# A change to a kernel

A Trainium2 kernel in raw Bass. Each change is traced through the code before it is run; then its result is given, and at the end why.

## The inputs

From the reference program:

~~~python
kernel_name = 'mk_flamingo_gated_d2_seqx_r8_c0b0f7'
~~~

The reference program's inputs, by name, type and shape:

~~~text
x: float32 [64, 64, 256]
ctx_512: float32 [64, 64, 64]
g_xattn: float32 [2]
g_ffn: float32 [2]
L0_ffn_gate_w: float32 [64, 256]
L0_ffn_gu_w: float32 [64, 128, 256]
L0_ffn_dp_w: float32 [64, 256, 64]
L0_ffn_sh_gate_w: float32 [64, 256]
L0_ffn_sh_up_w: float32 [64, 256]
L0_ffn_sh_down_w: float32 [256, 64]
L0_ffn_sh_gate1_w: float32 [1, 256]
L1_xattn_Wc: float32 [256, 256]
L1_xattn_bc: float32 [256]
L1_ffn_w_fc: float32 [1024, 256]
L1_ffn_w_proj: float32 [256, 1024]
~~~

## The kernel

This version passes the check below. Parts that the changes do not touch are left out, as marked.

~~~python
import numpy as np
import concourse.bass as bass
from concourse import mybir
ALU = mybir.AluOpType
ACT = mybir.ActivationFunctionType
AX = mybir.AxisListType
F32 = mybir.dt.float32
F16 = mybir.dt.float16
BF16 = mybir.dt.bfloat16
I32 = mybir.dt.int32
RMAX = bass.bass_isa.ReduceOp.max
P = 128
B, S, H = 64, 64, 256
# ... lines 14 to 21 left out
KT = H // P
FF = 1024
NF = FF // P
PW = KT * 2 * P + H
SMW = 4 * 64
EW = 3 * H
SW = KT * P + H
EX1 = E + 1
XW = 2 * H
NHALF = 2
HT = NT // NHALF
HTOK = HT * P
TILES = 192
GT = 4
NG = TILES // GT
# ... lines 37 to 52 left out
NKD = 8
# ... lines 54 to 96 left out
def tile_columns():
    at, out = 0, {}
    for name, width in (("tix", TILES), ("t128", TILES), ("thr", HT), ("ebase", 1)):
# ... lines 100 to 102 left out
def tile_table():
# ... lines 104 to 110 left out
    put("thr", np.arange(HT)[None, :] * P)
# ... lines 112 to 124 left out
def inside(t):
    return not known(t) or 0 <= t < NT
def past(t, n):
    return not known(t) or t >= n
def sweep(eng, step, last):
    for t in range(-3, 4):
        step(t, t % NKD)
    with eng.Fori(4, NT - 2 * NKD + 5, NKD) as t:
        for q in range(NKD):
            step(t + q, (4 + q) % NKD)
    for t in range(NT - 4, last + 1):
        step(t, t % NKD)
# ... lines 137 to 149 left out
def flamingo_block(nc, x_in, ctx, ctxT, gates, consts, wpairs, wsmall, wshdown, wc_in, bc_in, wfc_in, wproj_in, out):
    sb = lambda name, shape, dt=F32: nc.alloc_sbuf_tensor(name, shape, dt)
    sem = nc.alloc_semaphore
    cols, CW = const_columns()
    x = sb("x", [P, NT, H])
# ... lines 155 to 158 left out
    KDS = sb("KDS", [P, 2 * NKD, 2 * S])
    KD = [KDS[:, 2 * n:2 * n + 2, :] for n in range(NKD)]
    gate = sb("gate", [P, 4])
    tg = sb("tg", [P, 4])
# ... lines 163 to 197 left out
    ON = [carve([H]) for _ in range(2)]
    ont_at = used[0]
    stage = [(carve([2 * KT, 2, I]), carve([2, H])) for _ in range(2)]
    used[0] = ont_at
    ONT = [carve([KT, P]) for _ in range(2)]
    XD = [carve([H]) for _ in range(2)]
# ... lines 204 to 214 left out
    XN = [carve([H]) for _ in range(2)]
# ... lines 216 to 237 left out
    shared = carve([H])
    cnt, ntw, endc, offc = (carve([NHALF]) for _ in range(4))
    GTC, ntf, ntf128, padf, AT = carve([NHALF, HT]), carve([NHALF], F16), carve([NHALF], F16), carve([NHALF], F16), carve([NHALF, TILES], F16)
# ... lines 241 to 250 left out
    YS = [carve([GT, H]) for _ in range(2)]
# ... lines 252 to 257 left out
    ys = [nc.dram_tensor(f"ys{h}", (YROWS, H), F32, kind="Internal").ap() for h in range(NHALF)]
# ... lines 259 to 262 left out
    YO = [carve([2 * H]) for _ in range(2)]
# ... lines 264 to 268 left out
    WP = fr[:, 10240:10240 + NF * H]
# ... lines 270 to 273 left out
    SLOTS = [[last_kb] + [kept[:, n * 8 * H:(n + 1) * 8 * H] for n in range(2)],
             [last_kb] + [fr[:, 18432 + n * 8 * H:18432 + (n + 1) * 8 * H] for n in range(2)]]
# ... lines 276 to 278 left out
    WP8 = hb[:, 10240:10240 + NF * H].rearrange("p (f h) -> p f h", f=NF)
    H8 = [hb[:, 12288 + 4096 * n:12288 + 4096 * (n + 1)].rearrange("p (f t) -> p f t", f=NF) for n in range(2)]
    bank8 = nc.alloc_psum_tensor("bank", [P, 8 * 512], F32)
    bank = [bank8[:, n * 512:(n + 1) * 512] for n in range(8)]
# ... lines 283 to 289 left out
    yb = [[bank[4 + 2 * j + m].rearrange("p (q h) -> p q h", q=2) for m in range(2)] for j in range(2)]
# ... lines 291 to 317 left out
    names = ("t1_ready", "q_ready", "bias_in", "vd_set", "vd_ready", "k16_ready", "mx_ready", "mx_done", "t2_ready", "q2_ready",
             "sc_ready", "ex_ready", "pv_ready", "pvs_ready", "ot_ready", "rc_done", "on_ready",
             "ont_ready", "onts_ready", "y_ready", "x_done")
    later = ("bias_in", "ont_ready", "onts_ready", "y_ready")
# ... lines 322 to 328 left out
    def tile_x(t):
        return x[:, bass.ds(t, 1), :].rearrange("p a h -> p (a h)") if not known(t) else x[:, t, :]
# ... lines 331 to 343 left out
    TOP = ("copy", "top", "negated", "replaced", "mask", "sum")
    INNER_STEPS = ("gate", "product", "low", "gain")
    PLACE = ("weighted", "position", "first8", "index")
    def top_at(step, t):
        return len(TOP) * t + TOP.index(step) + 1
    def inner_at(step, t):
        return len(INNER_STEPS) * t + INNER_STEPS.index(step) + 1
    def place_at(step, t):
        return len(PLACE) * t + PLACE.index(step) + 1
    mnames = ("xd", "gu", "sl", "in", "ih", "ih2", "il", "dn", "ye", "ya", "ix", "key", "key8", "wt8", "wt", "cb", "w8")
    M = {n: sem("m_" + n) for n in mnames}
    NGG = NHALF * NG
    fnames = ("tp_ready", "xf_ready", "am_done", "amx", "ams", "abs_ready", "c_done", "sx_ready", "u_done", "x8_ready",
              "wam", "was", "wabs", "wc_done", "wu_done", "w8_ready", "hm_done",
              "hr", "fs", "h_ready", "r_ready", "hs_ready", "hc_done", "hu_done", "h8_ready", "y_ready", "y_done")
    F = {n: sem("f_" + n) for n in fnames}
    with nc.Block() as block:
        def kd_done(t, q, layer):
            nk = LAYERS[layer][0]
            each = 16 * nk // NKD
            before = 0 if layer == 0 else 16 * LAYERS[0][0] * NT // NKD
            return before + each * (t + NKD - q) if known(t) else t * each + (before + each * (NKD - q))
        FILLS = 16 * NHALF * (NPAIR - 1)
        IX_DONE = NHALF + NT + 1
        ADDS = 9
        def got_all(eng, tile):
            for i in range(NSENT):
                eng.wait_ge(got[i], sent_count(i, tile + 1))
        @block.sync
        def _(sp):
# ... lines 374 to 377 left out
            def own_rows(layer):
# ... lines 379 to 381 left out
                for n in range(nk // 2):
                    at = slice(n * rp + 2 * d, n * rp + 2 * d + 2)
                    sp.dma_start(KDS[at], consts[at, a:a + 2 * S].unsqueeze(1).to_broadcast([2, 2 * NKD, 2 * S])).then_inc(d_own, 16)
# ... lines 385 to 400 left out
            def pair(n, dst, done):
                sp.dma_start(dst[0].rearrange("p m e i -> p (m e i)"), wpairs[:, bass.ds(n, 1), 0:KT * 2 * P].rearrange("p a w -> p (a w)")).then_inc(done, 16)
                for half in range(2):
                    sp.dma_start(dst[1][half * I:(half + 1) * I], wpairs[:, bass.ds(n, 1), KT * 2 * P:PW].rearrange("(e i) a w -> i e (a w)", e=2)).then_inc(done, 16)
# ... lines 405 to 426 left out
            sp.wait_ge(A[0]["x_done"], NT)
# ... lines 428 to 435 left out
            for i in range(NSENT):
                sp.wait_ge(sent[i], sent_count(i, HT))
# ... lines 438 to 441 left out
            def rows(g):
                h, a = g // NG, g % NG * GT
                _, v = nc.values_load_multi_w_load_instructions(TAB[0:1, h, 1, a:a + GT], engines=[sp.engine], min_val=0, max_val=XROWS - P,
                                                                skip_runtime_bounds_check_because="the table's rows all lie inside")
                return v
            def fetch(g):
                v = rows(g)
                for q in range(GT):
                    if g >= 2 and q % 2 == 0:
                        sp.wait_ge(R_["tp"], NT + 2 * (g - 2) + q // 2 + 1)
                    sp.dma_start(RAW[g % 2][:, q, :], xs[g // NG][bass.ds(v[q], P), :]).then_inc(d_xr[g % 4], 16)
            def store(g):
                sp.wait_ge(M["ye"], g + 1)
                sp.wait_ge(M["ya"], g + 1)
                a = g % NG * GT * P
                sp.dma_start(ys[g // NG][a:a + GT * P, :].rearrange("(q p) h -> p q h", p=P), YS[g % 2]).then_inc(d_ys[g % 2], 16)
            for g in range(3):
                fetch(g)
            for g in range(NGG + 1):
                if g + 3 == NG:
                    for i in range(NSENT):
                        sp.wait_ge(sent[i], sent_count(i, NT))
                if g + 3 < NGG:
# ... lines 465 to 467 left out
                if g == NG:
# ... lines 469 to 472 left out
                if g == NGG - 1:
                    sp.wait_ge(M["cb"], ADDS * HT)
                    for part in range(2):
                        again(part)
            sp.wait_ge(M["dn"], NGG)
            sp.wait_ge(M["ye"], NGG)
            sp.wait_ge(M["ya"], NGG)
            for i in range(2):
                sp.wait_ge(d_ys[i], 16 * NGG // 2)
# ... lines 482 to 484 left out
            sp.dma_start(bc, bc_in.rearrange("(a d) -> a d", a=1).to_broadcast([P, H])).then_inc(d_late, 16)
            for t in range(2, NT // 4):
                keys(t, 1)
            with sp.Fori(0, NCH) as c:
                for i in range(2):
                    sp.wait_ge(F["y_done"], 2 * c + i + 1)
                    stand_alone(sp, side_s)
                    sp.dma_start(ov[:, bass.ds(c * TPC + 2 * i, 2), :], YO[i].rearrange("p (a h) -> p a h", h=H)).then_inc(stored[i], 16)
# ... lines 493 to 495 left out
        def _(pool):
# ... lines 497 to 500 left out
            def rstd(t, j, layer):
                n, l = STAT_BASE[layer] + t + 1, LNS[layer]
                pool.wait_ge(l["mv"], n)
                pool.tensor_tensor(ve[:, j, :], mv[:, j, 1:2], epsilon[:, :], ALU.add).then_inc(l["ve"], 1)
                pool.wait_ge(l["ve"], n)
                pool.tensor_tensor(rs[:, j, :], ve[:, j, :], neghalf[:, :], ALU.pow).then_inc(l["rs"], 1)
            def deviations(t, j):
# ... lines 508 to 515 left out
                pool.tensor_tensor(ve[:, at, :], mv[:, at, 1:2], epsilon[:, :].unsqueeze(1).to_broadcast([P, k, 1]), ALU.add).then_inc(ve2, 1)
                pool.wait_ge(ve2, n)
                pool.tensor_tensor(rs[:, at, :], ve[:, at, :], neghalf[:, :].unsqueeze(1).to_broadcast([P, k, 1]), ALU.pow).then_inc(rs2, 1)
            def attention(layer, a):
# ... lines 520 to 524 left out
                else:
                    pool.wait_ge(M["ye"], NGG)
                    pool.wait_ge(M["ya"], NGG)
# ... lines 528 to 536 left out
                def step(t, q):
                    j = q % 2
                    if layer == 0 and inside(t - 1):
                        pool.wait_ge(whi_done, 2 * t)
                        stand_alone(pool, side_v)
                        pool.tensor_tensor(gu_view(t - 1, SW), stage[1 - j][0].rearrange("p m e i -> p e m i"), gu_view(t - 1, 0), ALU.subtract).then_inc(wlo_done, 1)
                    if layer == 0 and inside(t + 3):
                        rstd(t + 3, 1 - j, 0)
                    if layer == 1 and (inside(t + 4) or inside(t - 3)):
                        deviations(t, j)
                    if layer == 1 and inside(t):
                        pool.wait_ge(LNA["out"], STAT_BASE[2] + t + 1)
                        pool.tensor_tensor(tile_x(t), tile_x(t), bcg, ALU.add).then_inc(a["bias_in"], 1)
                    if layer == 0 and inside(t + 1):
                        if known(t) and t in (-1, 2):
                            pool.wait_ge(d_ctx[t > 0], 32)
                        if past(t, 1):
                            pool.wait_ge(a["pv_ready"], t)
                            stand_alone(pool, side_v)
                        pool.tensor_tensor(VD[1 - j].rearrange("p b (n h w) -> p (b n) h w", h=2, w=P // nk)[:, :, :, 0:d],
                                           V[:, bass.ds((t + 1) * 2, 2), :].rearrange("p b (n h d) -> p (b n) h d", h=2, d=d),
                                           ones[:, 0:2].unsqueeze(1).unsqueeze(3).to_broadcast([P, 2 * npair, 2, d]), ALU.mult).then_inc(a["vd_ready"], 1)
                    if layer == 0 and inside(t - 1):
                        pool.wait_ge(wlo_done, 2 * t - 1)
                        stand_alone(pool, side_v)
                        pool.wait_ge(a["vd_ready"], min(t + 2, NT) if known(t) else t + 2)
                        stand_alone(pool, side_v)
                        pool.tensor_tensor(RW[I:P, bass.ds(2 * t - 2, 2), KT * P:SW], stage[1 - j][1][I:P],
                                           RW[I:P, bass.ds(2 * t - 2, 2), KT * P:SW], ALU.subtract).then_inc(wlo_done, 1)
                        pool.wait_ge(wlo_done, 2 * t)
                        stand_alone(pool, side_v)
                if layer == 0:
                    sweep(pool, step, LAST[layer])
                else:
# ... lines 571 to 584 stand in the diff
                    pool.wait_ge(got[n % NSENT], 16 * (n // NSENT))
                if k == 0 and t >= NSLOT:
                    pool.wait_ge(M["cb"], ADDS * (t - NSLOT + 1))
                pool.indirect_dma_start(SLOTS[t // HT][t % NSLOT][:, k * H:(k + 1) * H], None, ys[t // HT],
                                        bass.IndirectOffsetOnAxis(ap=idx[:, t, k:k + 1], axis=0)).then_inc(got[n % NSENT], 16)
            attention(0, A[0])
            pool.wait_ge(A[0]["x_done"], NT)
            for t in range(0, NT, LNB):
                n, l = STAT_BASE[1] + t + LNB, LNS[1]
                pool.wait_ge(l["mv"], n)
                pool.tensor_tensor(ver[:, t:t + LNB, :], mvr[:, t:t + LNB, 1:2], epsilon[:, :].unsqueeze(1).to_broadcast([P, LNB, 1]), ALU.add).then_inc(l["ve"], LNB)
                pool.wait_ge(l["ve"], n)
                pool.tensor_tensor(rsr[:, t:t + LNB, :], ver[:, t:t + LNB, :], neghalf[:, :].unsqueeze(1).to_broadcast([P, LNB, 1]), ALU.pow).then_inc(l["rs"], LNB)
            for t in range(NT):
                pool.wait_ge(R_["lo"], t + 1)
                pool.wait_ge(R_["place"], place_at("index", t))
                for n in range(t * 8, t * 8 + 8):
                    if n >= NSENT:
                        pool.wait_ge(sent[n % NSENT], 16 * (n // NSENT))
                    pool.indirect_dma_start(xs[t // HT], bass.IndirectOffsetOnAxis(ap=at_row[:, t, n % 8:n % 8 + 1], axis=0), ROW[t % NROW], None).then_inc(sent[n % NSENT], 16)
# ... lines 605 to 609 left out
            for i in range(2):
                pool.wait_ge(d_ys[i], 16 * NG // 2)
            for n in range(8 * HT):
                gather(n)
            for i in range(2):
                pool.wait_ge(d_ys[i], 16 * NGG // 2)
# ... lines 616 to 618 left out
            def rounded_x(c, j):
# ... lines 620 to 623 left out
                pool.tensor_tensor(UX[j], UX[j], CX[j], ALU.add).then_inc(F["u_done"], 1)
# ... lines 625 to 631 left out
        def _(act):
# ... lines 633 to 639 left out
            act.activation(tg[:, :], gate[:, :], ACT.Tanh).then_inc(tanh_done, 1)
            def attention(layer, a):
# ... lines 642 to 650 left out
                def step(t, q):
                    j = q % 2
                    if inside(t):
                        for n in range(npair // 2):
                            exps(t, j, n)
                    if inside(t + 2):
                        act.wait_ge(a["t1_ready"], t + 3)
                        act.copy(Q1[j], bank[0].rearrange("p (g s) -> p g s", g=G)).then_inc(a["q_ready"], 1)
                    if inside(t):
                        for n in range(npair // 2, npair):
                            exps(t, j, n)
                    if inside(t - 1):
                        act.wait_ge(a["pv_ready"], t)
                        act.copy(PVS.rearrange("p g (b s) -> p g b s", b=2),
                                 bank[1].rearrange("p (b g s) -> p g b s", b=2, g=G)).then_inc(a["pvs_ready"], 1)
                    if inside(t + 1):
                        act.wait_ge(a["t2_ready"], t + 2)
                        act.copy(Q2[1 - j], bank[0].rearrange("p (g s) -> p g s", g=G)).then_inc(a["q2_ready"], 1)
                    if layer == 1 and inside(t - 2):
                        act.wait_ge(a["ont_ready"], t - 1)
                        act.copy(ONT[j], bank[6][:, 0:H].rearrange("p (k t) -> p k t", k=KT)).then_inc(a["onts_ready"], 1)
                    if layer == 0 and inside(t):
                        if known(t) and t < 2:
                            act.wait_ge(d_stage[t], 48)
                        else:
                            act.wait_ge(d_w, 48 * (t - 1))
                        act.copy(gu_view(t, 0), stage[j][0].rearrange("p m e i -> p e m i")).then_inc(whi_done, 1)
                        act.copy(RW[:, bass.ds(2 * t, 2), KT * P:SW], stage[j][1]).then_inc(whi_done, 1)
                    if layer == 1 and known(t) and t == 3:
                        act.wait_ge(d_ctx[1], 64)
                    if layer == 1 and inside(t + 1):
                        for half in range(2):
                            act.copy(value_blocks(layer, 1 - j, half), value_rows(layer, t + 1, half)).then_inc(a["vd_ready"], 1)
                    if layer == 1 and inside(t - 4):
                        act.wait_ge(F["tp_ready"], t - 3)
                        act.copy(XF[:, :, bass.ds((t - 4) * P, P)], bank[7][:, 0:H].rearrange("p (k t) -> p k t", k=KT)).then_inc(F["xf_ready"], 1)
                    if layer == 1 and known(t) and 0 <= t < 4:
                        weight_magnitudes(t)
                sweep(act, step, LAST[layer])
            attention(0, A[0])
            act.wait_ge(A[0]["x_done"], NT)
            act.wait_ge(d_route, 16 * 5)
            act.copy(RCST[:, 0:RCW], rcf).then_inc(R_["base"], 1)
            act.copy(RW[:, E, 0:KT * P].rearrange("p (k w) -> p k w", k=KT), smf[:, :, E:E + 2 * I]).then_inc(R_["split"], 1)
            act.copy(RW[:, E, KT * P:SW], shared).then_inc(R_["split"], 1)
            def high(t):
# ... lines 697 to 700 left out
                act.copy(ROW[t % NROW][:, 0:H], XN[t % 2]).then_inc(R_["hi"], 1)
            def turned(t):
# ... lines 703 to 706 left out
                act.copy(XT[t % 2], tpb[t % 2]).then_inc(R_["xt"], 1)
# ... lines 708 to 719 left out
            def shared_high(t):
# ... lines 721 to 723 left out
                act.copy(SIH[0:I], SIN[0:I]).then_inc(R_["sih"], 1)
# ... lines 725 to 734 left out
            def turned_rows(g):
                act.wait_ge(R_["tp"], NT + 2 * g + 1)
                if g >= 2:
                    act.wait_ge(M["gu"], (g - 2) * GT + 2)
                act.copy(XTP[g % 2][:, 0:2], tpm[0]).then_inc(R_["xt"], 1)
            turned_rows(0)
            for g in range(NGG + 1):
                j = g % 2
                if g + 1 < NGG:
                    turned_rows(g + 1)
                if g < NGG:
                    act.wait_ge(M["gu"], (g + 1) * GT)
                    if g >= 2:
                        act.wait_ge(M["in"], g - 1)
                    act.activation(SL[j], gub[j][0:I, :], ACT.Silu).then_inc(M["sl"], 1)
                    act.wait_ge(M["in"], g + 1)
                    if g >= 2:
                        act.wait_ge(M["dn"], g - 1)
                    act.copy(IH[j][0:I], IN[j].rearrange("p (q t) -> p q t", q=GT)).then_inc(M["ih"], 1)
                if g >= 1:
                    i = g - 1
# ... lines 756 to 762 stand in the diff
            def magnitudes(c, j):
                if past(c, 2):
                    act.wait_ge(F["x8_ready"], c - 1)
                act.activation(CX[j].rearrange("p (k t) -> p k t", k=KT), XF[:, :, bass.ds(c * CH, CH)], ACT.Abs,
                               scale=FS[:, 17:18]).then_inc(F["abs_ready"], 1)
                if past(c, 1):
                    act.activation(UX[j].rearrange("p (k t) -> p k t", k=KT), XF[:, :, bass.ds(c * CH, CH)], ACT.Copy,
                                   scale=FS[:, 11:12]).then_inc(F["sx_ready"], 1)
            tiles(act, NCH, magnitudes)
            act.wait_ge(F["fs"], 1)
            def squares(c, j):
                def square(f):
                    n = c * NF + f
                    act.wait_ge(F["r_ready"], n + 1)
                    if past(c, 1) or f >= 4:
                        act.wait_ge(F["hu_done"], n - 3)
                    act.activation(HS[f % 4], R[f % 4], ACT.Square).then_inc(F["hs_ready"], 1)
                for f in range(NF):
# ... lines 781 to 789 left out
        def _(dve):
            def stats(t, j, layer):
                n, l = STAT_BASE[layer] + t + 1, LNS[layer]
                dve.bn_stats(st[:, j, :], tile_x(t)).then_inc(l["stats"], 1)
# ... lines 794 to 801 left out
            def biggest(dst, src, done):
                dve.tensor_reduce(dst, src, AX.X, ALU.max, apply_absolute_value=True).then_inc(done, 1)
            def weight_scales(s):
# ... lines 805 to 807 left out
                elif s == 1:
# ... lines 809 to 816 left out
            def quantise(src, inv, cc, uu, n, kind):
# ... lines 818 to 820 left out
                dve.scalar_tensor_tensor(uu, src, inv, cc, ALU.mult, ALU.add).then_inc(F[kind + "u_done"], 1)
# ... lines 822 to 828 left out
            def attention(layer, a):
# ... lines 830 to 836 left out
                else:
                    dve.wait_ge(d_late, 16 * 2)
                    dve.tensor_scalar(bcg, bc, tg[:, 1:2], None, ALU.mult).then_inc(bcg_done, 1)
# ... lines 840 to 858 left out
                def query(t, j, q):
                    norm(t, j, ln, XG[q].rearrange("p g (n w) -> p g n w", n=npair)[:, :, :, 0:2 * d].rearrange("p g n (k d) -> p g n k d", d=d),
                         tile_x(t).rearrange("p (n k g d) -> p g n k d", n=npair, g=G, d=d))
# ... lines 862 to 869 left out
                def first_step(t, q):
# ... lines 871 to 876 left out
                    if inside(t + 2):
                        short_keys(t + 2, (q + 2) % NKD)
                    if inside(t + 3):
# ... lines 880 to 883 left out
                        dve.bn_stats(st[:, 1 - j, :], tile_x(t + 3)).then_inc(LNA["stats"], 1)
                    if inside(t - 2):
                        weighted(t - 2, j)
                    if inside(t + 3):
                        dve.wait_ge(LNA["stats"], t + 4)
                        stand_alone(dve, side_v)
                        dve.bn_aggr(mv[:, 1 - j, :], st[:, 1 - j, :]).then_inc(LNA["mv"], 1)
                    if inside(t + 1):
                        maxima(t + 1, (q + 1) % NXG, 2)
                        maxima(t + 1, (q + 1) % NXG, 3)
                    if inside(t - 2):
                        dve.wait_ge(a["on_ready"], t - 1)
                        dve.scalar_tensor_tensor(tile_x(t - 2), ON[j], tg[:, 0:1], tile_x(t - 2), ALU.mult, ALU.add).then_inc(a["x_done"], 1)
                    if inside(t + 3):
                        query(t + 3, 1 - j, (q + 3) % NXG)
                def second_step(t, q):
                    j = q % 2
                    if inside(t + 1):
                        maxima(t + 1, (q + 1) % NXG, 0)
                        maxima(t + 1, (q + 1) % NXG, 1)
# ... lines 904 to 909 stand in the diff
                        dve.wait_ge(rs2, t + 4)
                    if inside(t - 4):
                        if past(t, 6):
                            dve.wait_ge(F["tp_ready"], t - 5)
                        norm(t - 4, 2 + j, 3, XD[j], tile_x(t - 4))
                    if inside(t + 3):
                        query(t + 3, 1 - j, (q + 3) % NXG)
# ... lines 917 to 929 stand in the diff
                    if inside(t + 4):
                        if t + 4 >= HT:
                            dve.wait_ge(M["cb"], ADDS * (t + 5))
                        stats(t + 4, j, ln)
                if layer == 0:
                    sweep(dve, first_step, LAST[layer])
                else:
                    stats(0, 0, ln)
                    for t in range(-3, LAST[layer] + 1):
                        second_step(t, t % NKD)
                        if t < 0:
                            weight_scales((0, 1, 3)[t + 3])
                        elif t < 4:
                            weight_rounding(t)
            attention(0, A[0])
            dve.wait_ge(A[0]["x_done"], NT)
            dve.wait_ge(d_route, 16 * 5)
            dve.tensor_copy(small_h[:, :, 0:E], smf[:, :, 0:E]).then_inc(R_["small"], 1)
            dve.tensor_copy(small_h[:, :, E:E + 1], smf[:, :, E + 2 * I:E + 2 * I + 1]).then_inc(R_["small"], 1)
# ... lines 949 to 955 left out
            def normalise(t):
# ... lines 957 to 960 left out
                dve.tensor_scalar(XN[t % 2], tile_x(t), mvr[:, t, 0:1], rsr[:, t, :], ALU.subtract, ALU.mult).then_inc(l["out"], 1)
            def low(t):
                dve.wait_ge(R_["hi"], t + 1)
                dve.tensor_tensor(ROW[t % NROW][:, H:2 * H], XN[t % 2], ROW[t % NROW][:, 0:H], ALU.subtract).then_inc(R_["lo"], 1)
            def shared_inner(t):
                dve.wait_ge(R_["sth"], t + 1)
                dve.scalar_tensor_tensor(SGU[0:I], STH[0:I], 1.0, bank[6][0:I, 0:P], ALU.add, ALU.mult).then_inc(R_["inner"], 1)
# ... lines 968 to 977 left out
            def shared_gain(t):
                j = t % 2
                dve.wait_ge(R_["ex"], 2 * t + 2)
                dve.tensor_scalar(sg[j], th[j], 0.25, 0.25, ALU.mult, ALU.add).then_inc(R_["inner"], 1)
            def shared_out(t):
# ... lines 983 to 985 left out
                dve.tensor_scalar(sg[j], sg[j], tg[:, 2:3], None, ALU.mult).then_inc(R_["xadd"], 1)
                dve.wait_ge(R_["xadd"], 2 * t + 1)
                dve.scalar_tensor_tensor(tile_x(t), bank[7][:, 0:H], sg[j], tile_x(t), ALU.mult, ALU.add).then_inc(R_["xadd"], 1)
            def top(t):
# ... lines 990 to 995 left out
                dve.wait_ge(R_["top"], top_at("copy", t))
# ... lines 997 to 1009 left out
                before = rcv("base") if t % HT == 0 else SUM[j]
                dve.tensor_tensor(SUM[1 - j], before, MK[j], ALU.add).then_inc(R_["top"], 1)
            def places(t):
# ... lines 1013 to 1016 left out
                if t % HT == HT - 1:
                    dve.tensor_tensor(cnt[0:E, t // HT:t // HT + 1], bank[4 + j][0:E, E:E + 1], tcv("ebase")[0:E], ALU.subtract).then_inc(R_["cn"], 1)
                dve.scalar_tensor_tensor(P1[:, t, :], bank[4 + j][:, 0:E], 1.0, MK[j], ALU.add, ALU.mult).then_inc(R_["place"], 1)
# ... lines 1020 to 1022 left out
                dve.tensor_scalar(at_row[:, t, :], p8[j], -1.0, None, ALU.add).then_inc(R_["place"], 1)
            for t in range(NT):
                n, l = STAT_BASE[1] + t + 1, LNS[1]
                dve.bn_stats(st[:, t % 4, :], tile_x(t)).then_inc(l["stats"], 1)
# ... lines 1027 to 1046 left out
            dve.tensor_reduce(ntw[0:E], GTC[0:E], AX.X, ALU.add).then_inc(R_["table"], 1)
# ... lines 1048 to 1065 left out
            for h in range(NHALF):
                dve.scalar_tensor_tensor(RO[0:1, h, :], bank[7][0:1, h * TILES:(h + 1) * TILES], -1.0, tcv("t128")[0:1], ALU.mult, ALU.add).then_inc(R_["table"], 1)
# ... lines 1068 to 1070 left out
            dve.scalar_tensor_tensor(RO[0:1], est, float(RS), RO[0:1], ALU.mult, ALU.add).then_inc(R_["table"], 1)
            dve.wait_ge(R_["table"], 4 * NHALF + 10)
            dve.tensor_scalar(TAB[0:1, :, 1, :], RO[0:1], float(E * RS), None, ALU.min).then_inc(R_["table"], 1)
            def own_places(h):
                own = P1[:, h * HT:(h + 1) * HT, :]
                dve.scalar_tensor_tensor(own, OFF[:, h:h + 1, :].to_broadcast([P, HT, E]), float(P), own, ALU.mult, ALU.add).then_inc(M["ix"], 1)
# ... lines 1077 to 1079 left out
            def own_index():
                dve.wait_ge(M["ix"], NHALF + NT)
                dve.wait_ge(d_fill, FILLS)
                dve.tensor_scalar(idx[:, :, :], P8, -1.0, None, ALU.add).then_inc(M["ix"], 1)
            def keys_of(n):
# ... lines 1085 to 1090 left out
                dve.scalar_tensor_tensor(KA, u, 0.125, EB, ALU.mult, ALU.add).then_inc(M["key"], 1)
# ... lines 1092 to 1098 left out
                dve.scalar_tensor_tensor(KB, KB, 2.0 ** 17, EB, ALU.mult, ALU.add).then_inc(M["key"], 1)
# ... lines 1100 to 1108 left out
            def shares(n):
                step = 2 ** 23 + 2 ** 22
                if n == 0:
                    dve.wait_ge(M["key8"], NT // 2)
                    dve.tensor_scalar(flat(W8), flat(K8A), float(step), None, ALU.add).then_inc(M["wt8"], 1)
                    dve.wait_ge(M["wt8"], 1)
                    dve.tensor_scalar(flat(W8), flat(W8), float(step), None, ALU.subtract).then_inc(M["wt8"], 1)
# ... lines 1116 to 1119 left out
                if n == 2:
                    dve.wait_ge(M["wt8"], 4)
                    dve.scalar_tensor_tensor(flat(K8A), flat(K8B), 2.0 ** -17, flat(K8A), ALU.mult, ALU.add).then_inc(M["wt8"], 1)
                    dve.wait_ge(M["wt8"], 5)
                    dve.tensor_reduce(SUW, K8A, AX.X, ALU.add).then_inc(M["wt8"], 1)
                if n == 3:
                    dve.wait_ge(M["wt8"], 6)
                    dve.reciprocal(SUW, SUW).then_inc(M["wt8"], 1)
                    dve.wait_ge(M["wt8"], 7)
                    dve.tensor_scalar(SUW, SUW, tg[:, 2:3], None, ALU.mult).then_inc(M["wt8"], 1)
                    dve.wait_ge(M["wt8"], 8)
                    dve.tensor_tensor(W8, K8A, SUW.unsqueeze(2).to_broadcast([P, NT, 8]), ALU.mult).then_inc(M["wt"], 1)
            def beside(g):
                if g < NHALF:
                    own_places(g)
                elif g < NHALF + 8:
                    for t in range(4 * (g - NHALF), 4 * (g - NHALF) + 4):
                        own_first8(t)
                elif g == NHALF + 8:
                    own_index()
                elif 12 <= g < 28:
                    keys_of(g - 12)
# ... lines 1142 to 1160 stand in the diff
                    dve.wait_ge(M["gu"], (g - 1) * GT)
                dve.tensor_copy(XTP[g % 2][:, 2:4], tpm[1]).then_inc(M["xd"], 1)
            turned_rows(0)
            for j in range(2):
                dve.memset(IL[j][I:P].rearrange("p q t -> p (q t)"), 0.0).then_inc(il_zero, 1)
            for g in range(NGG + 1):
                j = g % 2
                if g + 1 < NGG:
                    turned_rows(g + 1)
                if g < NGG:
                    dve.wait_ge(M["gu"], (g + 1) * GT)
                    dve.wait_ge(M["sl"], g + 1)
                    if g >= 2:
# ... lines 1174 to 1180 stand in the diff
                        dve.wait_ge(d_ys[i % 2], 16 * (i // 2))
                    dve.tensor_copy(YS[i % 2][:, 0:2, :], yb[i % 2][0]).then_inc(M["ye"], 1)
                if g < NGG:
                    dve.wait_ge(M["ih"], g + 1)
                    if g >= 2:
                        dve.wait_ge(M["dn"], g - 1)
# ... lines 1187 to 1195 stand in the diff
            dve.wait_ge(F["am_done"], NT)
            biggest(FS[:, 0:1], AM[:, :], F["am_done"])
            dve.wait_ge(F["amx"], 3)
            dve.tensor_scalar(FS[:, 8:9], FS[:, 3:4], 1.0 / FP8_MAX, 1e-6, ALU.mult, ALU.max).then_inc(F["ams"], 1)
            dve.wait_ge(F["ams"], 1)
            dve.reciprocal(FS[:, 11:12], FS[:, 8:9]).then_inc(F["ams"], 1)
            dve.wait_ge(F["ams"], 2)
            dve.tensor_scalar(FS[:, 17:18], FS[:, 11:12], GRID, None, ALU.mult).then_inc(F["ams"], 1)
            dve.tensor_tensor(FS[:, 16:17], FS[:, 8:9], FS[:, 9:10], ALU.mult).then_inc(F["ams"], 1)
            dve.wait_ge(F["ams"], 4)
            def round_x(c, j):
                both = lambda ap: ap.rearrange("p (k t) -> p k t", k=KT)
                if past(c, 2):
                    dve.wait_ge(F["x8_ready"], c - 1)
                if known(c) and c == 0:
                    quantise(XF[:, :, 0:CH], FS[:, 11:12], both(CX[j]), both(UX[j]), c, "")
                    dve.wait_ge(F["u_done"], 1)
                    dve.tensor_tensor(X8[:, :, 0:CH], both(UX[j]), both(CX[j]), ALU.subtract).then_inc(F["x8_ready"], 1)
# ... lines 1214 to 1237 left out
            dve.tensor_scalar(FS[:, 23:24], FS[:, 15:16], tg[:, 3:4], None, ALU.mult).then_inc(F["ams"], 1)
            dve.wait_ge(F["ams"], 9)
            def rounding(c, j):
                for f in range(NF):
# ... lines 1242 to 1246 left out
                    if f == 0 and past(c, 2):
                        dve.wait_ge(F["y_ready"], (c - 1) * 2)
# ... lines 1249 to 1252 left out
            def finish(c, j):
                for i in range(2):
                    dve.wait_ge(F["y_ready"], 2 * c + i + 1)
                    if past(c, 1):
                        dve.wait_ge(stored[i], 16 * c)
                    dve.scalar_tensor_tensor(YO[i], bank[4 + 2 * j + i][:, :], FS[:, 23:24],
                                             x[:, bass.ds(c * TPC + 2 * i, 2), :].rearrange("p a h -> p (a h)"),
                                             ALU.mult, ALU.add).then_inc(F["y_done"], 1)
# ... lines 1261 to 1263 left out
        def _(pe):
            def attention(layer, a):
# ... lines 1266 to 1270 left out
                def maxima(t, j, gp):
# ... lines 1272 to 1275 left out
                    for g in range(2 * gpu):
                        for b in range(2):
                            for r in range(2):
                                rows = slice(r * 64, (r + 1) * 64)
                                last[r] = pe.matmul(bank[2 + r][b * S:(b + 1) * S, g * hk * S:(g + 1) * hk * S],
                                                    Q1[j][rows, gp * 2 * gpu + g, b * S:(b + 1) * S], K16[j][rows, b, 0:hk * S],
# ... lines 1282 to 1284 left out
                def scores(t, q):
# ... lines 1286 to 1288 left out
                    for b in range(2):
                        for n in range(npair):
                            rows = slice(n * rp, (n + 1) * rp)
                            mm = pe.matmul(bank[4 + n][:, b * 256:(b + 1) * 256], KD[q][rows, b, :], Q2[q % 2][rows, :, b * S:(b + 1) * S],
# ... lines 1293 to 1306 left out
                def step(t, q):
# ... lines 1308 to 1334 left out
                    if inside(t - 2) and layer == 1:
                        pe.wait_ge(a["on_ready"], t - 1)
                        if past(t, 3):
                            pe.wait_ge(a["x_done"], t - 2)
# ... lines 1339 to 1345 left out
                    if inside(t - 2) and layer == 1:
                        pe.wait_ge(a["onts_ready"], t - 1)
                        for k in range(KT):
                            mm = pe.matmul(bank[6][:, H:2 * H], ONT[j][:, k, :], wc[:, k, :], start=(k == 0), stop=(k == KT - 1))
                        mm.then_inc(a["y_ready"], 1)
# ... lines 1351 to 1361 left out
                sweep(pe, step, LAST[layer])
            attention(0, A[0])
            pe.wait_ge(A[0]["x_done"], NT)
# ... lines 1365 to 1372 left out
            def ranks(t):
# ... lines 1374 to 1378 left out
                mm = pe.matmul(bank[4 + j][:, 0:E], rcv("ones"), rcv("base") if t % HT == 0 else SUM[j], start=False, stop=True)
                if t % HT == HT - 1:
# ... lines 1381 to 1389 left out
            def logits(t):
# ... lines 1391 to 1393 left out
                if t >= 2:
                    pe.wait_ge(R_["top"], top_at("copy", t - 2))
# ... lines 1396 to 1403 left out
            def shared_down(t):
# ... lines 1405 to 1409 left out
                pe.matmul(bank[7][:, 0:H], SIH, w0, start=True, stop=False)
                pe.matmul(bank[7][:, 0:H], SIL[0:I], w0[0:I], start=False, stop=True).then_inc(R_["sdn"], 1)
# ... lines 1412 to 1438 left out
            def experts(g):
                h, a = g // NG, g % NG * GT
                _, v = nc.values_load_multi_w_load_instructions(TAB[0:1, h, 0, a:a + GT], engines=[pe.engine], min_val=0, max_val=E - 1,
                                                                skip_runtime_bounds_check_because="the table holds 0 to E - 1 alone")
                return v
# ... lines 1444 to 1454 left out
            def gate_up(g, q, v):
                j = g % 2
                if q == 0:
                    if g >= 2:
                        pe.wait_ge(M["in"], g - 1)
                    pe.wait_ge(R_["xt"], NT + g + 1)
                if q == 2:
                    pe.wait_ge(M["xd"], g + 1)
                wx = RW[:, bass.ds(v[q], 1), :].rearrange("p a w -> p (a w)")
                split(gub[j][:, q * P:(q + 1) * P], lambda a, w, k: wx[:, w * SW + k * P:w * SW + (k + 1) * P],
                      lambda a, w, k: XTP[j][:, q, a * KT + k, :]).then_inc(M["gu"], 1)
            def down(g, v):
                j = g % 2
                if g == 0:
                    pe.wait_ge(il_zero, 2)
                pe.wait_ge(M["il"], g + 1)
                pe.wait_ge(M["ih2"], g + 1)
                for q in range(GT):
                    if g >= 2 and q == 0:
                        pe.wait_ge(M["ye"], g - 1)
                    if g >= 2 and q == 2:
                        pe.wait_ge(M["ya"], g - 1)
                    wx = RW[:, bass.ds(v[q], 1), KT * P:SW].rearrange("p a w -> p (a w)")
                    o = yb[j][q // 2][:, q % 2, :]
# ... lines 1479 to 1496 stand in the diff
            pe.wait_ge(F["w8_ready"], 4)
            def hidden(c, f, at):
                for k in range(KT):
                    mm = pe.matmul(bank[at][:, :], WF8[:, k, f * P:(f + 1) * P], X8[:, k, bass.ds(c * CH, CH)],
                                   start=(k == 0), stop=(k == KT - 1))
                return mm
            def first_pass(c, j):
                pe.wait_ge(F["x8_ready"], c + 1)
                for f in range(NF):
                    if f % FGRP == 0 and past(c, 1):
                        pe.wait_ge(F["hm_done"], 2 * c + f // FGRP - 1)
                    mm = hidden(c, f, f)
                    if f % FGRP == FGRP - 1:
                        mm.then_inc(F["h_ready"], 1)
            def product(j, i, f):
                return pe.matmul(bank[4 + 2 * j + i // 2][:, (i % 2) * H:(i % 2 + 1) * H], H8[j][:, f, i * P:(i + 1) * P], WP8[:, f, :],
                                 start=(f == 0), stop=(f == NF - 1))
            def project(c, j):
# ... lines 1515 to 1517 left out
                for i in range(TPC):
                    for f in range(NF):
                        mm = product(j, i, f)
                    if i % 2:
                        mm.then_inc(F["y_ready"], 1)
# ... lines 1523 to 1538 left out
            for i in (1, 3):
                for f in range(NF):
                    mm = product(j, i, f)
                mm.then_inc(F["y_ready"], 1)
def kernel(**inputs):
# ... lines 1544 to 1550 left out
    dp = a["L0_ffn_dp_w"].reshape(NPAIR, 2, H, I).transpose(1, 3, 0, 2).reshape(P, NPAIR, H)
    small = np.concatenate([by_k(a["L0_ffn_gate_w"]), by_k(a["L0_ffn_sh_gate_w"]), by_k(a["L0_ffn_sh_up_w"]),
                            by_k(np.broadcast_to(a["L0_ffn_sh_gate1_w"], (E, H)))], axis=2)
    arrays = {
        "x": a["x"].reshape(B * S, H),
# ... lines 1556 to 1566 left out
        "wproj": a["L1_ffn_w_proj"].T.reshape(NF, P, H).transpose(1, 0, 2).reshape(P, NF * H),
# ... lines 1568 to 1574 left out
    out = nc.dram_tensor("out", (B * S, H), F32, kind="ExternalOutput").ap()
# ... lines 1576 to 1578 left out
    return r.results[0]["out"].reshape(B, S, H)
~~~

## The check

Each version is built for the chip and then run in the instruction-level simulator with its race detector on. The run must end, and the outputs must be finite and agree with the reference within bounds. A version can fail by a data race, a semaphore race, a deadlock, NaN or inf, wrong values, a read of memory that it has not written, or a refusal by the build. The simulator fills memory that was never written with NaN and refuses most reads of bytes that still belong to an earlier tile.

## Change 1, to the kernel above

~~~diff
--- before.py
+++ after.py
@@ -571,14 +571,16 @@
                     for t in range(-3, LAST[layer] + 1):
                         if t == -3:
                             deviations(t - 1, 0)
-                        for n in range(9 * (t + 3) // 2, min(9 * (t + 4) // 2, 8 * HT)):
+                        step(t, t % NKD)
+                        for n in range(asked(t), asked(t + 1)):
                             gather(8 * HT + n)
-                        step(t, t % NKD)
                         if t == -2:
                             pool.wait_ge(F["wam"], 2)
                             pool.partition_all_reduce(FS[:, 4:6], FS[:, 1:3], P, RMAX).then_inc(F["amx"], 1)
                         if t == NT - 1:
                             pool.partition_all_reduce(FS[:, 14:15], FS[:, 1:2], P, RMAX).then_inc(F["amx"], 1)
+            def asked(t):
+                return 8 * (t + 3) if t < 0 else min(24 + 104 * t // 23, 8 * HT)
             def gather(n):
                 t, k = n // 8, n % 8
                 if n >= NSENT:
@@ -756,7 +758,11 @@
                     act.wait_ge(M["dn"], i + 1)
                     if i >= 2:
                         act.wait_ge(d_ys[i % 2], 16 * (i // 2))
-                    act.copy(YS[i % 2][:, 2:4, :], yb[i % 2][1]).then_inc(M["ya"], 1)
+                    if i < NG:
+                        act.copy(YS[i % 2][:, 2:4, :], yb[i % 2][1]).then_inc(M["ya"], 1)
+                    else:
+                        act.copy(YS[i % 2][:, 0:2, :], yb[i % 2][0]).then_inc(M["ye"], 1)
+                        act.copy(YS[i % 2][:, 2:4, :], yb[i % 2][1]).then_inc(M["ya"], 1)
             attention(1, A[1])
             act.wait_ge(F["ams"], 4)
             act.wait_ge(F["xf_ready"], NT)
@@ -904,6 +910,10 @@
                     if inside(t - 2):
                         inverse(t - 2)
                         weighted(t - 2, j)
+                    if inside(t - 3):
+                        dve.wait_ge(a["y_ready"], t - 2)
+                        dve.wait_ge(a["bias_in"], t - 2)
+                        dve.scalar_tensor_tensor(tile_x(t - 3), bank[6][:, H:2 * H], tg[:, 1:2], tile_x(t - 3), ALU.mult, ALU.add).then_inc(a["x_done"], 1)
                     if inside(t + 2):
                         short_keys(t + 2, (q + 2) % NKD)
                     if t + 4 >= 1 and (inside(t + 3) or inside(t - 4)):
@@ -917,13 +927,8 @@
                     if inside(t - 4):
                         dve.wait_ge(LND["out"], t - 3)
                         dve.tensor_reduce(AM[:, bass.ds(t - 4, 1)], XD[j], AX.X, ALU.max, apply_absolute_value=True).then_inc(F["am_done"], 1)
-                    if inside(t - 2):
-                        dve.wait_ge(a["y_ready"], t - 1)
-                        dve.wait_ge(a["bias_in"], t - 1)
-                        dve.scalar_tensor_tensor(tile_x(t - 2), bank[6][:, H:2 * H], tg[:, 1:2], tile_x(t - 2), ALU.mult, ALU.add).then_inc(a["x_done"], 1)
-                    for i in range(HT):
-                        if t == (8 * i + 7) * 2 // 9 - 1:
-                            combine(HT + i)
+                    for m in range(*(min(max((t + 2 + z) * 91 // 18, 0), ADDS * HT) for z in range(2))):
+                        combine(HT + m // ADDS, m % ADDS)
                     if inside(t - 3):
                         dve.wait_ge(a["x_done"], t - 2)
                         stats(t - 3, 3 - j, 3)
@@ -1142,19 +1147,21 @@
                     keys_first8(g - 12)
                 elif 28 <= g < 32:
                     shares(g - 28)
-            def combine(t):
+            def combine(t, n):
                 w = (W8 if t < HT else W8L)[:, t, :]
                 rows = SLOTS[t // HT][t % NSLOT].rearrange("p (k h) -> p k h", k=8)
                 done = ADDS * t
-                got_all(dve, t)
-                dve.tensor_scalar(rows[:, 0, :], rows[:, 0, :], w[:, 0:1], None, ALU.mult).then_inc(M["cb"], 1)
-                for k in range(1, 8):
-                    if k >= 2:
-                        dve.wait_ge(M["cb"], done + k - 1)
-                    acc = tile_x(t) if k % 2 else rows[:, 0, :]
-                    dve.scalar_tensor_tensor(acc, rows[:, k, :], w[:, k:k + 1], acc, ALU.mult, ALU.add).then_inc(M["cb"], 1)
-                dve.wait_ge(M["cb"], done + 8)
-                dve.tensor_tensor(tile_x(t), tile_x(t), rows[:, 0, :], ALU.add).then_inc(M["cb"], 1)
+                if n == 0:
+                    got_all(dve, t)
+                    dve.tensor_scalar(rows[:, 0, :], rows[:, 0, :], w[:, 0:1], None, ALU.mult).then_inc(M["cb"], 1)
+                elif n < 8:
+                    if n >= 2:
+                        dve.wait_ge(M["cb"], done + n - 1)
+                    acc = tile_x(t) if n % 2 else rows[:, 0, :]
+                    dve.scalar_tensor_tensor(acc, rows[:, n, :], w[:, n:n + 1], acc, ALU.mult, ALU.add).then_inc(M["cb"], 1)
+                else:
+                    dve.wait_ge(M["cb"], done + 8)
+                    dve.tensor_tensor(tile_x(t), tile_x(t), rows[:, 0, :], ALU.add).then_inc(M["cb"], 1)
             def turned_rows(g):
                 dve.wait_ge(R_["tp"], NT + 2 * g + 2)
                 if g >= 2:
@@ -1174,7 +1181,7 @@
                         dve.wait_ge(M["ih"], g - 1)
                         dve.wait_ge(M["il"], g - 1)
                     dve.tensor_tensor(IN[j], gub[j][I:P, :], SL[j], ALU.mult).then_inc(M["in"], 1)
-                if g >= 1:
+                if 1 <= g <= NG:
                     i = g - 1
                     dve.wait_ge(M["dn"], i + 1)
                     if i >= 2:
@@ -1187,9 +1194,8 @@
                     dve.tensor_copy(IH[j][I:P], IH[j][0:I]).then_inc(M["ih2"], 1)
                     dve.tensor_tensor(IL[j][0:I], IN[j].rearrange("p (q t) -> p q t", q=GT), IH[j][0:I], ALU.subtract).then_inc(M["il"], 1)
                 beside(g)
-                for t in range(HT):
-                    if g == NG + 6 + 5 * t // 2:
-                        combine(t)
+                for m in range(*(min(max((g - NG - 6 + z) * 7 // 2, 0), ADDS * HT) for z in range(2))):
+                    combine(m // ADDS, m % ADDS)
             dve.wait_ge(M["dn"], NGG)
             dve.tensor_copy(W8L, W8).then_inc(M["w8"], 1)
             attention(1, A[1])
@@ -1479,18 +1485,20 @@
                     pe.matmul(o, IH[j][:, q, :], wx, start=True, stop=False)
                     mm = pe.matmul(o, IL[j][:, q, :], wx, start=False, stop=True)
                 mm.then_inc(M["dn"], 1)
-            held = [None, None]
+            held = [None, None, None]
+            held[0] = experts(0)
             for q in range(GT):
                 turn_rows(0, q)
             for g in range(NGG + 1):
                 if g < NGG:
-                    held[g % 2] = experts(g)
                     for q in range(GT):
-                        gate_up(g, q, held[g % 2])
+                        gate_up(g, q, held[g % 3])
                         if g + 1 < NGG:
                             turn_rows(g + 1, q)
+                if g + 1 < NGG:
+                    held[(g + 1) % 3] = experts(g + 1)
                 if g >= 1:
-                    down(g - 1, held[(g - 1) % 2])
+                    down(g - 1, held[(g - 1) % 3])
             pe.wait_ge(M["ye"], NGG)
             pe.wait_ge(M["ya"], NGG)
             attention(1, A[1])
~~~

### Trace

1. Hunks in order.
 - Pool, layer 1: the second-half gathers move behind `step(t, ...)`, and their pace becomes `asked(t)`. Touches `SLOTS[1]`, `got`, `M["cb"]`.
 - ACT, expert loop: for `i >= NG` it also copies `yb[i % 2][0]` to `YS[i % 2][:, 0:2]` and increments `M["ye"]`.
 - DVE `second_step`: the residual add moves from tile t-2 late in the step to tile t-3 after `weighted`. Touches bank 6, `x_done`.
 - DVE: `combine` in layer 1 is spread as single instructions at rate 91/18.
 - DVE: `combine(t, n)` becomes one of nine instructions.
 - DVE, expert loop: its `ye` copy ends at g = NG, and combines run at rate 7/2.
 - PE: `experts(g + 1)` is loaded before `down(g - 1)`, with three `held` entries.

2. Constants. B·S/P gives NT = 32, so HT = 16; NG = 48, NGG = 96, ADDS = 9. `SLOTS` has three entries per half. NSLOT is not printed and is taken as 3.

3. `asked`: -3→0, -2→8, -1→16, 0→24, 1→28, 2→33, 23→128. It is continuous and stops at 128, so each of the 128 gathers is asked once. `def asked` stands before `attention(0, A[0])` is called, so the name exists.

4. Layer 1 combine counts after step t are (t+3)·91//18: t=-3→0, -2→5, -1→10, 0→15, 1→20, 25→141, 26→144 by the clamp. All 144 are issued, provided LAST[1] reaches 26. The `tile_x(t - 4)` branch must reach tile 31, so it does.

5. Can DVE wait in `got_all` for a gather that Pool issues only after DVE's same step? Pool's `deviations(t)` needs the statistics of tile t+4, issued at the end of DVE step t, so Pool's gathers at t follow DVE step t. DVE step t must therefore live on n < asked(t).
 - t=-2: tile 0 of the half, needs 8, has 8.
 - t=-1: m = 5..9, and m = 9 opens tile 1, needs 16, has 16.
 - t=1: tile 2, needs 24, has 28. t=3: tile 3, 32 against 37. t=8: m = 54 opens tile 6, 56 against 60.
 - t=12: tile 8, 72 against 78. t=14: tile 9, 80 against 87. t=16: tile 10, 88 against 96.
 - t=21: tile 13, 112 against 118. t=23: tile 14, 120 against 128. t=25: tile 15, 128 against 128.
 Each demand is covered.

6. The opposite wait is `pool.wait_ge(M["cb"], ADDS * (t - NSLOT + 1))`. Half tile i needs 9(i-2) combine steps. Pool t=0: tile 3 needs 9, DVE has 15. t=1: tile 4, 18 against 20. t=10: tile 9, 63 against 65. t=17: tile 13, 99 against 101. t=19: tile 14, 108 against 111. t=21: tile 15, 117 against 121. Tiles 0 to 2 need at most 144, reached in the expert loop. There is no cycle.

7. `stats(t + 4)` waits `ADDS * (t + 5)`. t=12 needs 153 and has 144+75. t=26 needs 279 and has 288. t=27 needs 288 and has 288. DVE issues those increments ahead of the wait, so it does not block itself.

8. `combine(t, n)`: n=0 waits for all gathers, and later pieces follow on the same engine. n=2 waits done+1, covering the write of `rows[:, 0]`. n=3 waits done+2, covering n=1's tile write. n=8 waits for all eight. Dependencies are the same, and `done` still matches the order of increments.

9. Expert loop counts: (g-54)·7//2. g=54 gives m = 0..2, and g=95 gives m = 143 up to the clamp 144. SP waits 144 at its g = 95. DVE's g=95 work needs fetch 95, which SP issued at g=92, so this wait does not feed itself. Shares end at g=31, before g=54.

10. `M["ye"]` now has two incrementing engines. Could ACT's 49th arrive before DVE's 48th, so that `ye >= 48` is met falsely? The `ye` wait in `down(48)` is `g - 1`, which by itself proves only ye 47. `d_ys[0] >= 384` proves store 46, again ye 47. But ACT at g=49 also executes `act.wait_ge(M["in"], g + 1)`, that is 50. DVE issues its 50th IN at g=49, after the i=47 copy at g=48. The Trainium skill's PSUM page calls the VectorE queue strict FIFO and says engine-attached updates fire on completion, so IN's update should follow the 48th `ye`. Printed code has the same order: `combine` reads `W8` with no printed wait on `wt`, but after IN, ACT's `ih` and back. This closes the question, with some residue as to how strictly the detector models completion order.

11. Buffers of that copy. `yb[0][0]` is complete at `dn >= 49`. PE rewrites it in `down(50)`, after `ye >= 49`. `YS[0]` was read by store 46, which the `d_ys` wait covers. ScalarE may read PSUM and write SBUF. SP's store waits for both `ye` and `ya`.

12. DVE no longer performs the i=95 copy, so may it enter layer 1 while ACT still fills `YS`? DVE's printed layer 1 opening is `dve.wait_ge(d_late, 16 * 2)`. The `bc` DMA that feeds it follows SP's `ye`, `ya` and both `d_ys` totals. PE and Pool wait for `ye` and `ya` themselves. `W8L` is copied earlier; its address is left out, but ACT was already writing the other half of `YS` at that point.

13. Residual add. DVE step t waits `y_ready >= t - 2`, which PE step t-1 supplies. `bias_in >= t - 2` comes from Pool step t-3. PE step t waits `on_ready >= t-1` and then `x_done >= t-2`; DVE issues `weighted(t-2)` and directly after it the add of tile t-3, whose x_done count is t-2. At t=3 the wait is 1 and DVE step 3 gives tile 0. There is no cycle.

14. Bank 6 holds the turned ON in `0:H` and y in `H:2H`. The transpose of tile t-2 follows `x_done >= t-2`, so DVE has finished reading tile t-3. ACT's ONT copy follows that transpose, and the next y follows `onts_ready`. No two engines meet in the bank. `stats(t - 3)` waits `x_done >= t - 2`, now met in the same step.

15. `held`: entry 0 is loaded before g=0. At g, (g+1)%3 differs from g%3 and (g-1)%3. g=95 loads nothing, and g=96 uses `held[2]` for 95. `experts(0)` now stands ahead of `turn_rows(0, q)`. PE's wait for `TAB` would be in the lines left out at 1412-1438 or 1444-1454 and cannot be judged. Twelve live values instead of eight may press registers; the Trainium skill does not say how many there are.

16. Deadlock counts close throughout, with a smallest margin of zero at t = -2, -1 and 25. The riskiest new access is ACT's `ye` increment, closed by `act.wait_ge(M["in"], g + 1)`. What remains is the detector's view of that order and the unseen `TAB` wait. The forecast is a pass; a semaphore race is the next most likely outcome.

Verdict before the run: it passes the check (chance of passing: 77 in 100).

### Result

The version passed the check. It also gave the right result on a Trainium2 chip.

## Why change 1 passed

A near version deadlocked:

~~~text
DeadlockException: Deadlock detected!
simulate(): machine quiescent with 19 timeline(s) still parked — deadlock:
  core 0 I-14020: parked on SemWait { wait: SyncWait { sync_type: semaphore, id: 110, ant_name: Some("got0"), wait_mode: sem_ge_imm, wait_value: Some(736), wait_reg: None }, receive_overhead_ns: 11 }
  core 0 I-35717: parked on SemWait { wait: SyncWait { sync_type: semaphore, id: 174, ant_name: Some("mx_done1"), wait_mode: sem_ge_imm, wait_value: Some(2), wait_reg: None }, receive_overhead_ns: 12 }
[cut]
~~~

From that version to this one:

~~~diff
--- before.py
+++ after.py
@@ -581,5 +581,5 @@
                             pool.partition_all_reduce(FS[:, 14:15], FS[:, 1:2], P, RMAX).then_inc(F["amx"], 1)
             def asked(t):
-                return 22 * (t + 3) // 3 if t < 0 else min(22 + 106 * t // 25, 8 * HT)
+                return 8 * (t + 3) if t < 0 else min(24 + 104 * t // 23, 8 * HT)
             def gather(n):
                 t, k = n // 8, n % 8
~~~

The tightest place is the pace of second-half gathers against DVE's combines. Pool at t runs `step(t, t % NKD)`, whose `deviations` (its first lines left out) appears to need the statistics that DVE issues last, in `stats(t + 4, j, ln)`. Only then does Pool issue gathers `asked(t)` to `asked(t + 1)`. So DVE step t may use only the first asked(t) gathers.

DVE at t=-2 runs m = 0..4, and m=0 calls `got_all` for the half's tile 0: eight gathers. `8 * (t + 3)` gives exactly 8. At t=-1, m=9 opens tile 1: 16 against 16.

The near version's `22 * (t + 3) // 3` gives 7 at t=-2. DVE waits for the eighth gather, and Pool sits in `step(-2, ...)` ahead of it, waiting for DVE: a cycle.

The message fits. `got0` at 736 is 46 increments of 16. With NSENT = 3 (inferred, not printed), gathers 0, 3, ..., 135 make 46, and 135 = 8·16 + 7 is that eighth gather. The park on `mx_done1` is likely a consequence. The deciding rule, in-order issue round a cycle of waits, comes from the code and the message.

The trace in hindsight. The forecast was right, and step 5 decided it: it found the demands and the zero margins at t=-2 and t=-1 that the near version breaks.

Two items in step 5 are false. The first is "t=16: tile 10, 88 against 96". m=90 lies in DVE's range 85..90 at t=15, where asked(15) = 91, so the margin is 3, not 8. The second is "t=25: tile 15, 128 against 128": m=135 is the last of DVE's range 131..135 at t=24, where asked(24) is also 128. The zero margin that step 16 places at t=25 is therefore at t=24. Both demands are still covered.

Step 5 rested on the left-out first lines of `deviations`, step 2 on an assumed NSLOT, step 15 on the unseen `TAB` wait. The result settles step 10's doubt about ACT's `ye` for the checker, and step 15's doubts about the `TAB` wait and registers for this build. The chip's right result shows no harm in that run.

To carry over. When a paced producer loop and a paced consumer loop also wait on each other per step, compare for every step what the consumer demands with what the producer has issued before its own wait, including the first negative steps.
